# A change to a kernel

A Trainium2 kernel in raw Bass. Each change is traced through the code before it is run; then its result is given, and at the end why.

## The inputs

From the reference program:

~~~python
kernel_name = 'mk_xattn_ffn_d2_seqx_r8_f9e1e2'
~~~

The reference program's inputs, by name, type and shape:

~~~text
x: float32 [8, 128, 256]
ctx_2048: float32 [8, 128, 256]
L0_xattn_theta_w: float32 [64, 128]
L0_xattn_theta_b: float32 [64]
L0_xattn_phi_w: float32 [64, 128]
L0_xattn_phi_b: float32 [64]
L0_xattn_g_w: float32 [64, 128]
L0_xattn_g_b: float32 [64]
L0_xattn_ln_gamma: float32 [64, 256]
L0_xattn_ln_beta: float32 [64, 256]
L0_xattn_out_w: float32 [128, 64]
L0_xattn_out_b: float32 [128]
L0_ffn_w_gate: float32 [1024, 256]
L0_ffn_w_up: float32 [1024, 256]
L0_ffn_w_down: float32 [256, 1024]
L1_xattn_Wq: float32 [256, 256]
L1_xattn_bq: float32 [256]
L1_xattn_Wkv: float32 [256, 512]
L1_xattn_bkv: float32 [512]
L1_xattn_Wp: float32 [256, 256]
L1_xattn_bp: float32 [256]
L1_ffn_w1: float32 [1024, 256]
L1_ffn_b1: float32 [1024]
L1_ffn_gamma: float32 [1024]
L1_ffn_beta: float32 [1024]
L1_ffn_w2: float32 [256, 1024]
L1_ffn_b2: float32 [256]
~~~

## The kernel

This version passes the check below. Parts that the changes do not touch are left out, as marked.

~~~python
from contextlib import ExitStack
import numpy as np
import concourse.bass as bass
from concourse import mybir
ALU = mybir.AluOpType
ACT = mybir.ActivationFunctionType
AX = mybir.AxisListType
F32 = mybir.dt.float32
BF16 = mybir.dt.bfloat16
I16 = mybir.dt.int16
U8 = mybir.dt.uint8
I32 = mybir.dt.int32
F16 = mybir.dt.float16
P = 128
T = 8
NP = T // 2
D = 256
F = 1024
# ... lines 19 to 25 stand in the diff
SLOT = 64
EPS = 1e-5
QMIN = 1e-8
LN255 = float(np.log(255.0))
# ... lines 30 to 44 left out
T_BANK, D_BANK, N_BANK, Q_BANK = 4, 5, 7, 6
# ... lines 46 to 54 left out
LAST_BANKS = (1, 2)
WIDE_BANK = (4, 2)
PAIR_BANK = (0, 2, 4, 6)
CTX_BANK = (6, 7, 6, 7)
# ... lines 59 to 65 stand in the diff
def gate_held_by(n):
    return max((m for m in range(n) if set(GATE_UP_BANKS[m]) & set(GATE_UP_BANKS[n])), default=None)
def projected_at(u):
    t, r = divmod(u - PROJ_LAG, H)
# ... lines 70 to 75 left out
def turned_by_tensor(w):
    return sum(by_tensor(i) for i in range(w + 1))
def turned_by_dma(w):
    return sum(not by_tensor(i) for i in range(w % R_RING, w + 1, R_RING))
# ... lines 80 to 92 left out
def build(nc, x, ctx_in, att_w, out_w, gam_bet, cols, ident, hada, blk, rows, wide_rows, w_gate, w_up, w_down,
          wq, wkv, wp, w1, w2, out):
    with ExitStack() as stack:
# ... lines 96 to 111 left out
        idh = sb("idh", [P, P], F16)
        one16 = sb("one16", [P, P], F16)
        shift = sb("shift", [P, 1])
        unshift = sb("unshift", [P, 1])
        h128 = sb("h128", [P, 3 * P])
# ... lines 117 to 135 left out
        am, amr, sd, fac, ymx, ycl, yrc, yqs, ydq, nmr = (small[:, i, :] for i in range(10))
# ... lines 137 to 154 left out
        inter = rb[:, 0:8192].rearrange("p (v c n) -> p v c n", v=2, c=FC)
        mixed = rb[:, 8192:12288].rearrange("p (c n) -> p c n", c=FC)
        mixes = [ra[:, 4096:8192].rearrange("p (c n) -> p c n", c=FC), mixed]
# ... lines 158 to 189 left out
        y8 = sB[:, :].bitcast(U8).rearrange("p (b n two) -> p b n two", b=2, two=2)[:, :, :, 0]
        y16 = sB[:, :].bitcast(F16).rearrange("p (b n) -> p b n", b=2)
# ... lines 192 to 213 left out
        ps = stack.enter_context(nc.psum_tensor("ps", [P, 8 * 512], F32))
        def bank(b, n=1):
            return ps[:, b * 512:(b + n) * 512]
        def bank16(b):
            return bank(b).bitcast(BF16)
        def half_bank(b):
            return bank(b).bitcast(F16)
# ... lines 221 to 234 left out
        dve_link = sem("dve_link")
        pool_link = sem("pool_link")
        ln_stats, ln_rstd, ln_out, ln_by_act = sem("ln_stats"), sem("ln_rstd"), sem("ln_out"), sem("ln_by_act")
        w_abs, w_tot, w_scale, w_int, w_tern = (sem(n) for n in ("w_abs", "w_tot", "w_scale", "w_int", "w_tern"))
# ... lines 239 to 243 left out
        c_t, c_t_sb, k_ps, k_hat, k_hi, k_three, k_tr, k_tr_sb = (
            sem(n) for n in ("c_t", "c_t_sb", "k_ps", "k_hat", "k_hi", "k_three", "k_tr", "k_tr_sb"))
# ... lines 246 to 254 left out
        gu_ps, g_scaled, g_silu, gu_out, mixed_to = (
            sem(n) for n in ("gu_ps", "g_scaled", "g_silu", "gu_out", "mixed_to"))
        y_ps, y_scale, y_int, y_tr, y_tr_sb, dn_ps, x2_done, y_zero, c1_ps, c1_sb = (
            sem(n) for n in ("y_ps", "y_scale", "y_int", "y_tr", "y_tr_sb", "dn_ps", "x2_done", "y_zero", "c1_ps", "c1_sb"))
# ... lines 259 to 275 left out
        c_d = ctx_in.rearrange("b p d -> p b d")
        o_d = out.rearrange("b p d -> p b d")
        w_d = [w_gate, w_up, w_down, w1, w2]
# ... lines 279 to 289 stand in the diff
            return buf[:, 2 * j:2 * j + 2, :]
        block = stack.enter_context(nc.Block())
        @block.sync
        def _(sp):
# ... lines 294 to 301 left out
            sp.dma_start(h128[:, :], hada).then_inc(ld_const, 16)
# ... lines 303 to 343 left out
        def _(pool):
            link_n = [0]
            def link(ins):
                link_n[0] += 1
                ins.then_inc(pool_link, 1)
                pool.wait_ge(pool_link, link_n[0])
            def rsqrt(src, tmp, dst, n, done):
                link(nc.gpsimd.tensor_scalar(tmp, src, EPS, 1.0, ALU.add, ALU.mult))
                nc.gpsimd.tensor_tensor(dst, tmp, mhalf[:, 0:n], ALU.pow).then_inc(done, 1)
# ... lines 353 to 359 left out
            nc.gpsimd.memset(shift[:, :], SHIFT)
# ... lines 361 to 371 left out
            def x_plus_ctx(j):
                pool.wait_ge(ld_x[j], 16)
                pool.wait_ge(ld_c[j], 16)
                nc.gpsimd.tensor_tensor(pair(xc, j), pair(xs, j), pair(cx, j), ALU.add).then_inc(xc_set, 1)
# ... lines 376 to 382 left out
            def k_parts(j):
# ... lines 384 to 387 left out
                link(nc.gpsimd.tensor_tensor(r3, h3, v[:, :, 0, :], ALU.subtract))
                link(nc.gpsimd.tensor_copy(v[:, :, 1, :], r3))
                nc.gpsimd.tensor_tensor(v[:, :, 2, :], r3, v[:, :, 1, :], ALU.subtract).then_inc(k_three, 1)
            def ln_and_shift(j):
                pool.wait_ge(ln_stats, NP + j + 1)
                c = slice(2 * j, 2 * j + 2)
                link(nc.gpsimd.tensor_scalar(ve[:, 1, c], mv[:, 1, c, 1], EPS, 1.0, ALU.add, ALU.mult))
# ... lines 395 to 405 left out
            ln_and_shift(1)
            k_parts(2)
            ln_and_shift(2)
# ... lines 409 to 417 stand in the diff
                pool.wait_ge(x2_done, 2 * j + 2)
                pool.wait_ge(ld_row, 16)
                nc.gpsimd.tensor_tensor(pair(x1, j), pair(x2, j),
                                        rowv["bp"].unsqueeze(1).to_broadcast([P, 2, D]), ALU.add).then_inc(x2b, 1)
            def x2_rstd_and_shift(j):
                pool.wait_ge(ln_stats, 2 * NP + j + 1)
                c = slice(2 * j, 2 * j + 2)
                link(nc.gpsimd.tensor_scalar(ve[:, 2, c], mv[:, 2, c, 1], EPS, 1.0, ALU.add, ALU.mult))
# ... lines 426 to 435 left out
            def x3_b2(t):
                pool.wait_ge(x3_done, t + 1)
                nc.gpsimd.tensor_tensor(x1[:, t, :], x3[:, t, :], rowv["b2"], ALU.add).then_inc(x3b, 1)
            def b1_part(step, piece):
# ... lines 440 to 447 left out
                elif step in (2, 5):
                    ins = nc.gpsimd.tensor_tensor(x, rowv["b1"][:, c] if step == 2 else x, y, ALU.add)
# ... lines 450 to 455 left out
            def inverse_part(step, tiles):
                if step == 0:
                    pool.wait_ge(tok_inv, NP + tiles.stop // 2)
                    pool.wait_ge(w_scale, W1 + 1)
                    link(nc.gpsimd.tensor_scalar(isd[:, tiles], amr[:, tiles], wrec[:, W1:W1 + 1], 127.0, ALU.mult, ALU.mult))
                if step == 1:
                    link(nc.gpsimd.tensor_copy(apart[:, tiles, 0:3], isd[:, tiles].unsqueeze(2).to_broadcast([P, tiles.stop - tiles.start, 3])))
                if step == 2:
                    link(nc.gpsimd.tensor_tensor(ires[:, tiles], isd[:, tiles], apart[:, tiles, 0], ALU.subtract))
                if step == 3:
                    link(nc.gpsimd.tensor_copy(apart[:, tiles, 3:5], ires[:, tiles].unsqueeze(2).to_broadcast([P, tiles.stop - tiles.start, 2])))
                if step == 4:
                    link(nc.gpsimd.tensor_tensor(ires[:, tiles], ires[:, tiles], apart[:, tiles, 3], ALU.subtract))
                if step == 5:
                    nc.gpsimd.tensor_copy(apart[:, tiles, 5], ires[:, tiles]).then_inc(a_parts, 1)
            def bias(u):
                t, h = divmod(u, H)
                pool.wait_ge(s_max, u + 1)
                nc.gpsimd.tensor_scalar(eb[:, u % 3:u % 3 + 1], nm[:, u % 3:u % 3 + 1], sq[:, t, h:h + 1],
                                        LN255, ALU.mult, ALU.add).then_inc(s_bias, 1)
            for u in range(U + 3):
                if u < U:
                    bias(u)
# ... lines 479 to 482 left out
                if projected_at(u - 3) is not None:
                    x3_b2(projected_at(u - 3))
                tl = projected_at(u - 2)
                if tl is not None and tl % 2 == 1:
# ... lines 487 to 495 left out
            def f_rstds(t):
                pool.wait_ge(f_sq, t + 1)
                c = slice(t, t + 1)
                link(nc.gpsimd.tensor_scalar(fvar[:, c], fsq[:, c], 1.0 / F, EPS, ALU.mult, ALU.add))
# ... lines 500 to 506 left out
            def last_ln_and_shift():
                pool.wait_ge(ln_stats, 4 * NP)
                link(nc.gpsimd.tensor_scalar(ve[:, 3, last_pair], mv[:, 3, last_pair, 1], EPS, 1.0, ALU.add, ALU.mult))
# ... lines 510 to 535 left out
        def _(act):
            A = nc.scalar.activation
# ... lines 538 to 541 left out
            nc.scalar.activation(idh[:, :], idf[:, :], ACT.Copy).then_inc(idb_set, 1)
            def thph_out(j):
# ... lines 544 to 546 left out
                A(thph[:, j, 0:D], b[:, 0:D], ACT.Identity, bias=col[:, 0:1])
                A(thph[:, j, D:2 * D], b[:, D:2 * D], ACT.Identity, bias=col[:, 1:2]).then_inc(a_thph_sb, 1)
            def exps(j):
# ... lines 550 to 552 left out
                for i in range(4):
                    ins = A(prob[:, j % 2, D * i:D * i + D], bank(PAIR_BANK[j], 2)[:, D * i:D * i + D], ACT.Exp,
                            bias=nmax[:, j, i:i + 1], accum_out=psm[:, j, i:i + 1])
                ins.then_inc(a_exp, 1)
            def pT_out(j):
# ... lines 558 to 560 left out
                A(probT[:, j % 2, :], bank(PAIR_BANK[j], 2), ACT.Copy).then_inc(a_pT_sb, 1)
            def tx_out(j):
                act.wait_ge(a_tx, j + 1)
                A(tx[:, j, :], bank(PAIR_BANK[j])[:, 0:D], ACT.Identity,
                  bias=col[:, 2:3]).then_inc(a_tx_sb, 1)
            def w_sums(i):
                act.wait_ge(ld_w[i], 16)
                A(tern[:, i, :], wslot(i), ACT.Abs, accum_out=wsum[:, i:i + 1]).then_inc(w_abs, 1)
            def w_round(i):
                act.wait_ge(w_scale, i + 1)
                if i >= 1:
                    act.wait_ge(w_tern, i)
                A(wint[:, :], wslot(i), ACT.Identity, scale=wrec[:, i:i + 1]).then_inc(w_int, 1)
            def ctxT_out(j):
                act.wait_ge(c_t, j + 1)
                A(ctxT[:, :, D * j:D * j + D], bank(CTX_BANK[j]).rearrange("p (c n) -> p c n", c=2),
                  ACT.Copy).then_inc(c_t_sb, 1)
            def k_high(j):
                act.wait_ge(k_hat, j + 1)
                if j >= 2:
                    act.wait_ge(k_tr, 2 * (j - 1))
                act.wait_ge(k_zero, 2)
                v = k3[j % 2].rearrange("p (a s d) -> p a s d", s=4, d=HD)
                A(v[:, :, 0, :], kh.rearrange("p (a d) -> p a d", d=HD), ACT.Copy).then_inc(k_hi, 1)
            def kT_out(t):
                act.wait_ge(k_tr, t + 1)
                A(kT[:, :, P * t:P * t + P], bank16(K_TR_BANK).rearrange("p (j n) -> p j n", j=H // 2),
                  ACT.Copy).then_inc(k_tr_sb, 1)
            def vT_out(c, hf):
                act.wait_ge(v_ps, 2 * c + hf + 1)
                A(vT[:, c, 512 * hf:512 * hf + 512], bank(V_BANK), ACT.Identity,
                  bias=col[:, 4 + c:5 + c]).then_inc(v_sb, 1)
            def v_round(c):
# ... lines 594 to 596 left out
                A(v8[:, c, :], vT[:, c, :], ACT.Identity, bias=shift[:, :], scale=va[:, 2, c:c + 1]).then_inc(v_q, 1)
            def v_out(c):
                act.wait_ge(v_tr, c + 1)
                A(vq[:, :, P * c:P * c + P], bank(V_TR_BANK).bitcast(I16).rearrange("p (t n) -> p t n", t=T),
                  ACT.Identity, bias=unshift[:, :]).then_inc(v_tr_sb, 1)
            def relu(j):
                act.wait_ge(a_aff, j + 1)
                A(hh[:, j, :], tx[:, j, :], ACT.Relu).then_inc(a_h, 1)
            def x1_normalise(j):
                act.wait_ge(ln_rstd, NP + j + 1)
                for t in (2 * j, 2 * j + 1):
                    ins = A(xn[:, t, :], x1[:, t, :], ACT.Identity, bias=nmr[:, t:t + 1], scale=rstd[:, 1, t:t + 1])
                ins.then_inc(ln_by_act, 1)
            def x1_round(j):
# ... lines 611 to 614 left out
                for i in range(2):
                    t = 2 * j + i
                    ins = A(x8[:, j % 2, D * i:D * i + D], xn[:, t, :], ACT.Identity, bias=shift[:, :],
                            scale=amr[:, t:t + 1])
                ins.then_inc(xq_done, 1)
            def x1T_out(j):
                act.wait_ge(xq_tr, j + 1)
                A(xqT[:, :, D * j:D * j + D],
                  bank(XQ_BANK)[:, 0:D].bitcast(I16).rearrange("p (c n) -> p c n", c=2),
                  ACT.Identity, bias=unshift[:, :]).then_inc(xq_tr_sb, 1)
            def sB_out(j):
                act.wait_ge(sb_ps, j + 1)
                A(sB[:, D * j:D * j + D], bank(SCALE_BANK)[:, 0:D], ACT.Identity,
                  scale=wmean[:, GATE:GATE + 1]).then_inc(sb_done, 1)
            def silu(n):
                act.wait_ge(g_scaled, n + 1)
                if n >= 2:
                    act.wait_ge(gu_out, n - 1)
                A(sl[:, n % 2, :], gs[:, n % 2, :], ACT.Silu).then_inc(g_silu, 1)
            def y_round(t):
                act.wait_ge(y_scale, t + 1)
# ... lines 636 to 642 stand in the diff
            thph_out(0)
            thph_out(1)
            thph_out(2)
            exps(0)
            ctxT_out(2)
            w_sums(0)
# ... lines 649 to 651 left out
            w_sums(1)
# ... lines 653 to 675 left out
            w_round(0)
# ... lines 677 to 684 left out
            w_round(1)
# ... lines 686 to 703 left out
            x1_round(3)
            silu(3)
            kT_out(7)
            sB_out(3)
# ... lines 708 to 715 stand in the diff
                  ACT.Copy).then_inc(n_tr_sb, 1)
            def x2_normalise(j):
                act.wait_ge(ln_rstd, 2 * NP + j + 1)
                for t in (2 * j, 2 * j + 1):
                    ins = A(xn[:, t, :], x2[:, t, :], ACT.Identity, bias=nmr[:, t:t + 1], scale=rstd[:, 2, t:t + 1])
                ins.then_inc(ln_by_act, 1)
            def q_copies(j):
# ... lines 723 to 725 left out
                for i in range(2):
                    A(q4[j % 2][:, F * i:F * i + F].rearrange("p (a s d) -> p a s d", s=4, d=HD),
                      ki[:, D * i:D * i + D].rearrange("p (a d) -> p a d", d=HD).unsqueeze(2).to_broadcast([P, H, 4, HD]),
                      ACT.Copy).then_inc(q_four, 1)
            def yT_out(t):
# ... lines 731 to 733 left out
                A(yTi[:, t % 2, :], bank(T_BANK).bitcast(I32), ACT.Copy).then_inc(y_tr_sb, 1)
            def qT_out(t):
                act.wait_ge(q_tr, t + 1)
                A(qT[:, t, :, :], bank16(N_BANK).rearrange("p (j n) -> p j n", j=H // 2),
                  ACT.Copy).then_inc(q_tr_sb, 1)
            def o_out(t):
# ... lines 740 to 742 left out
                A(oT[:, t % 2, :, :], bank(7)[:, 0:D].rearrange("p (c n) -> p c n", c=2),
                  ACT.Copy).then_inc(o_tr_sb, 1)
            def move(w):
# ... lines 746 to 748 left out
                A(rT[w % R_RING].bitcast(I32), bank(7).bitcast(I32), ACT.Copy).then_inc(s_moved, 1)
            def attention(u):
                if u < U:
# ... lines 752 to 760 left out
                    A(esc[u % E_RING], bank(2 * (u % 3), 2), ACT.Exp, bias=eb[:, u % 3:u % 3 + 1], scale=sq[:, t, h:h + 1],
                      accum_out=es[:, t % 2, h:h + 1]).then_inc(s_exp, 1)
                w = u - MOVE_LAG
                if 0 <= w < U - 1 and by_tensor(w):
                    move(w)
# ... lines 766 to 777 stand in the diff
            y_round(3)
            yT_out(3)
            w_round(4)
            x2_normalise(0)
# ... lines 782 to 818 left out
            def gelu(t):
                act.wait_ge(f_ps, t + 1)
                act.wait_ge(f_sd, t // 2 + 1)
                A(hw[t], bank(WIDE_BANK[t % 2], 2), ACT.Gelu, scale=sd[:, t:t + 1],
                  accum_out=fsum[:, t:t + 1]).then_inc(f_gelu, 1)
            def f_squares(t):
# ... lines 825 to 827 left out
                A(squares, hw[t], ACT.Square, bias=fneg[:, t:t + 1], accum_out=fsq[:, t:t + 1]).then_inc(f_sq, 1)
            def f_round(t):
# ... lines 830 to 832 left out
                A(yi[:, t % 2, :], hw[t], ACT.Identity, bias=shift[:, :], scale=yrc[:, t:t + 1]).then_inc(f_int, 1)
            def fT_out(t):
# ... lines 835 to 837 left out
                A(fTi[:, t % 2, :], bank(t % 2).bitcast(I32), ACT.Copy).then_inc(f_tr_sb, 1)
            def last_f_round():
                act.wait_ge(f_scale, T)
                A(yi[:, 1, 0:HF], hw[T - 1][:, 0:HF], ACT.Identity, bias=shift[:, :],
                  scale=yrc[:, T - 1:T]).then_inc(f_int, 1)
            def last_normalise():
                act.wait_ge(ln_rstd, 4 * NP)
                for t in (T - 2, T - 1):
                    ins = A(xn[:, t, :], x3[:, t, :], ACT.Identity, bias=nmr[:, t:t + 1], scale=rstd[:, 3, t:t + 1])
                ins.then_inc(ln_by_act, 1)
            def last_round():
                act.wait_ge(tok_inv, 2 * NP)
                for i in range(2):
                    t = T - 2 + i
                    ins = A(xqi[:, 1, D * i:D * i + D], xn[:, t, :], ACT.Identity, scale=amr127[:, t:t + 1])
# ... lines 853 to 877 left out
        def _(dve):
            V = nc.vector
            link_n = [0]
            def link(ins):
                link_n[0] += 1
                ins.then_inc(dve_link, 1)
                dve.wait_ge(dve_link, link_n[0])
            def ln_statistics(stage_i, j, src):
                for t in (2 * j, 2 * j + 1):
                    ins = V.bn_stats(st[:, t, 0, :], src[:, t, :])
# ... lines 888 to 891 left out
            def ln_apply(stage_i, j, src):
                dve.wait_ge(ln_rstd, NP * stage_i + j + 1)
                for t in (2 * j, 2 * j + 1):
                    ins = V.tensor_scalar(xn[:, t, :], src[:, t, :], mv[:, stage_i, t, 0:1],
                                          rstd[:, stage_i, t:t + 1], ALU.subtract, ALU.mult)
# ... lines 897 to 900 left out
            def a_maximum(j):
                dve.wait_ge(a_sc, j + 1)
                V.tensor_reduce(nmax[:, j, :], bank(PAIR_BANK[j], 2).rearrange("p (i n) -> p i n", i=4), AX.X,
# ... lines 904 to 911 left out
            def a_moments(j):
# ... lines 913 to 916 left out
                V.scalar_tensor_tensor(out=mvt[:, j, 1:2], in0=m, scalar=m, in1=mvt[:, j, 1:2],
                                       op0=ALU.mult, op1=ALU.add).then_inc(a_mom, 1)
            def a_variance(j):
# ... lines 920 to 923 left out
                V.tensor_tensor(s[:, 1:2], s[:, 1:2], s[:, 2:3], ALU.subtract).then_inc(a_var, 1)
            def a_affine(j):
# ... lines 926 to 928 left out
                link(V.scalar_tensor_tensor(out=hh[:, j, :], in0=tx[:, j, :], scalar=s[:, 0:1],
                                            in1=gb[:, 0, :], op0=ALU.subtract, op1=ALU.mult))
                V.scalar_tensor_tensor(out=tx[:, j, :], in0=hh[:, j, :], scalar=s[:, 3:4],
                                       in1=gb[:, 1, :], op0=ALU.mult, op1=ALU.add).then_inc(a_aff, 1)
            def a_residual(j):
                dve.wait_ge(a_w, j + 1)
                dve.wait_ge(xc_set, j + 1)
                V.scalar_tensor_tensor(out=pair(x1, j), in0=bank(PAIR_BANK[j]).rearrange("p (b n) -> p b n", b=2),
                                       scalar=col[:, 3:4], in1=pair(xc, j), op0=ALU.add,
                                       op1=ALU.add).then_inc(a_x1, 1)
            def quantise_rows(psum, bias, factor, scale, out_i):
                link(V.tensor_tensor(kb.rearrange("p (b n) -> p b n", b=2), psum.rearrange("p (b n) -> p b n", b=2),
                                     bias.unsqueeze(1).to_broadcast([P, 2, D]), ALU.add))
                kb3 = kb.rearrange("p (a d) -> p a d", d=HD)
                link(V.tensor_reduce(ka[:, :], kb3, AX.X, ALU.max, apply_absolute_value=True))
# ... lines 944 to 949 left out
            def k_quant(j):
                dve.wait_ge(k_ps, j + 1)
                k3d = bank(K_BANK).rearrange("p (a d) -> p a d", d=HD)
                link(V.tensor_reduce(ka[:, :], k3d, AX.X, ALU.max, apply_absolute_value=True))
# ... lines 954 to 961 left out
            def v_scale(c):
                dve.wait_ge(v_sb, 2 * c + 2)
                link(V.tensor_reduce(va[:, 0, c:c + 1], vT[:, c, :], AX.X, ALU.max, apply_absolute_value=True))
                link(V.tensor_scalar(va[:, 1, c:c + 1], va[:, 0, c:c + 1], 1.0 / 127.0, QMIN, ALU.mult, ALU.max))
# ... lines 966 to 972 stand in the diff
                dve.wait_ge(w_int, i + 1)
                dst = tern[:, i, :].bitcast(F16) if i in (DOWN, W2) else tern[:, i, :]
                V.tensor_scalar(dst, wint[:, :], 1.0, -1.0, ALU.min, ALU.max).then_inc(w_tern, 1)
            def token_maxima(j, n):
# ... lines 977 to 982 left out
                V.tensor_reduce(am[:, 2 * j:2 * j + 2], pair(xn, j), AX.X, ALU.max,
                                apply_absolute_value=True).then_inc(tok_max, 1)
# ... lines 985 to 1079 left out
            w_clip(0)
            v_scale(1)
            a_affine(3)
            w_clip(1)
# ... lines 1084 to 1088 left out
            def g_scale(n):
                hf, c = divmod(n, FC)
                dve.wait_ge(gu_ps, n + 1)
                dve.wait_ge(sb_done, 2 * hf + 2)
                if n >= 2:
                    dve.wait_ge(g_silu, n - 1)
                V.tensor_tensor(gs[:, n % 2, :], bank(GATE_UP_BANKS[n][0]), sB[:, 512 * hf:512 * hf + 512],
                                ALU.mult).then_inc(g_scaled, 1)
            def gu_product(n):
                hf, c = divmod(n, FC)
                dve.wait_ge(g_silu, n + 1)
                if n == 4:
                    dve.wait_ge(v_tr, 2)
# ... lines 1102 to 1114 stand in the diff
                    V.tensor_tensor(dst[:, :, 1], src[:, :, 0], src[:, :, 1], ALU.subtract).then_inc(mixed_to, 1)
            g_scale(0)
            g_scale(1)
            gu_product(0)
# ... lines 1119 to 1127 left out
            g_scale(5)
            gu_product(4)
            for n in range(6, 2 * FC + 2):
                if n < 2 * FC:
# ... lines 1132 to 1145 stand in the diff
                V.tensor_scalar(yqs[:, c], yrc[:, c], fac[:, c], 128.0, ALU.mult, ALU.mult).then_inc(y_scale, 1)
            def y_residual(t):
                dve.wait_ge(dn_ps, t + 1)
                V.scalar_tensor_tensor(out=x2[:, t, :], in0=bank(D_BANK)[:, 0:D], scalar=ydq[:, t:t + 1],
                                       in1=x1[:, t, :], op0=ALU.mult, op1=ALU.add).then_inc(x2_done, 1)
            def q_quant4(j):
# ... lines 1152 to 1154 left out
                quantise_rows(bank(Q_BANK), rowv["bq"], 0.25, sq[:, 2 * j:2 * j + 2, :].rearrange("p t h -> p (t h)"),
# ... lines 1156 to 1172 left out
            def o_residual(t):
                dve.wait_ge(p_ps, t + 1)
                dve.wait_ge(x2b, t // 2 + 1)
                V.tensor_tensor(x3[:, t, :], bank(7)[:, D:2 * D], x1[:, t, :], ALU.add).then_inc(x3_done, 1)
            def token_scale(j):
                tj = slice(2 * j, 2 * j + 2)
                V.tensor_scalar(sd[:, tj], am[:, tj], wmean[:, W1:W1 + 1], 1.0 / 127.0, ALU.mult,
                                ALU.mult).then_inc(f_sd, 1)
            def attention(u):
                if u < U:
# ... lines 1183 to 1185 left out
                    V.tensor_reduce(nm[:, u % 3:u % 3 + 1], bank(2 * (u % 3), 2), AX.X, ALU.max,
# ... lines 1187 to 1191 left out
                if projected_at(u) is not None:
                    o_residual(projected_at(u))
                for step in range(2, 9):
                    tl = projected_at(u - step)
                    if tl is None or tl % 2 == 0:
# ... lines 1197 to 1214 left out
                ln_statistics(2, j, x2)
            def down_correction():
                dve.wait_ge(c1_ps, 1)
                V.tensor_scalar(corr1[0:1, :], bank(D_BANK)[0:1, 0:D], -SHIFT / FP16_UNIT, None, ALU.mult).then_inc(c1_sb, 1)
# ... lines 1219 to 1239 stand in the diff
            w_clip(3)
            scale_wp()
            y_scales(4)
            y_residual(2)
            w_clip(4)
# ... lines 1245 to 1273 left out
            def f_centre(t):
                dve.wait_ge(f_mean, t + 1)
                V.scalar_tensor_tensor(out=centred[t % 2], in0=hw[t], scalar=fneg[:, t:t + 1], in1=rowv["gamma"],
                                       op0=ALU.add, op1=ALU.mult).then_inc(f_centred, 1)
            def f_scales(t):
# ... lines 1279 to 1281 left out
                link(V.scalar_tensor_tensor(out=hw[t], in0=centred[t % 2], scalar=frs[:, c], in1=rowv["beta"],
                                            op0=ALU.mult, op1=ALU.add))
                link(V.tensor_reduce(ymx[:, c], hw[t], AX.X, ALU.max, apply_absolute_value=True))
                V.tensor_scalar(ycl[:, c], ymx[:, c], 1.0 / 127.0, EPS / 127.0, ALU.mult, ALU.max).then_inc(f_limit, 1)
                dve.wait_ge(f_limit, t + 1)
                V.reciprocal(yrc[:, c], ycl[:, c]).then_inc(f_scale, 1)
            def f_residual(t):
# ... lines 1289 to 1291 left out
                V.scalar_tensor_tensor(out=xn[:, t, :], in0=bank(6 + t % 2)[:, 0:D],
                                       scalar=fac[:, t:t + 1], in1=x1[:, t, :], op0=ALU.mult,
                                       op1=ALU.add).then_inc(f_out, 1)
            def last_f_round():
# ... lines 1296 to 1298 left out
                V.tensor_scalar(yi[:, 1, HF:F], hw[T - 1][:, HF:F], yrc[:, T - 1:T], SHIFT, ALU.mult,
                                ALU.add).then_inc(f_int, 1)
# ... lines 1301 to 1350 left out
        def _(pe):
            M = nc.tensor.matmul
            TR = nc.tensor.transpose
# ... lines 1354 to 1449 left out
            def v_project(c, hf):
# ... lines 1451 to 1454 left out
                else:
                    pe.wait_ge(v_sb, 2 * c + hf)
# ... lines 1457 to 1491 left out
            def k_transposes(t):
# ... lines 1493 to 1498 left out
                head_transposes(t, k3[(t // 2) % 2], bank16(K_TR_BANK), k_tr)
            def w_total(i, b):
                pe.wait_ge(w_abs, i + 1)
                M(b[:, i:i + 1], ones[:, :], wsum[:, i:i + 1], start=True, stop=True).then_inc(w_tot, 1)
            def keep_busy(n):
                for i in range(n):
                    M(bank(SPARE_BANK)[:, 0:P], one16[:, :], one16[:, :], start=True, stop=True)
# ... lines 1506 to 1545 left out
            w_total(0, bank(SUM_BANK))
# ... lines 1547 to 1551 left out
            w_total(1, bank(SUM_BANK))
# ... lines 1553 to 1562 left out
            token_transposes(0, 0, half_bank(XQ_BANK)[:, 0:512])
            def gate_up(n):
                hf, c = divmod(n, FC)
# ... lines 1566 to 1580 left out
                if gate_held_by(n) is not None:
                    pe.wait_ge(gu_out, gate_held_by(n) + 1)
                for w, b in zip((GATE, UP), GATE_UP_BANKS[n]):
                    for k in range(2):
                        ins = M(bank(b), tern[:, w, F * k + P * c:F * k + P * c + P],
                                xqT[:, k, 512 * hf:512 * hf + 512], start=(k == 0), stop=(k == 1))
                ins.then_inc(gu_ps, 1)
            token_transposes(1, 1, half_bank(XQ_BANK)[:, 0:512])
# ... lines 1589 to 1592 left out
            token_transposes(2, 2, half_bank(XQ_BANK)[:, 0:512])
            gate_up(2)
            k_transposes(7)
            gate_scale(3)
# ... lines 1597 to 1615 stand in the diff
                pe.wait_ge(shift_set, 1)
                w = tern[:, i, :].bitcast(F16)
                for c in range(FC):
                    ins = M(bank(b)[0:1, 0:D], one16[:, 0:1], w[:, D * c:D * c + D], start=(c == 0), stop=(c == FC - 1))
                ins.then_inc(done, 1)
            def y_transposes(t):
                pe.wait_ge(y_int, t + 1)
# ... lines 1623 to 1629 stand in the diff
                w = tern[:, DOWN, :].bitcast(F16)
                pe.wait_ge(y_tr_sb, t + 1)
                if t >= 1:
                    pe.wait_ge(x2_done, t)
                else:
                    pe.wait_ge(c1_sb, 1)
                M(b, one16[0:1, :], corr1[0:1, :], start=True, stop=False)
                for c in range(FC):
                    ins = M(b, yT16[:, t % 2, P * c:P * c + P], w[:, D * c:D * c + D], start=False, stop=(c == FC - 1))
# ... lines 1639 to 1648 stand in the diff
                    pe.wait_ge(n_tr_sb, in_n_bank[0])
                if in_n_bank[1] > 0:
                    pe.wait_ge(q_tr_sb, in_n_bank[1])
            def n_transposes(j):
                pe.wait_ge(ln_by_act, NP + j + 1)
                n_bank_read()
                for c in range(2):
                    for i in range(2):
                        ins = TR(bank(N_BANK)[:, D * c + P * i:D * c + P * i + P], xn[:, 2 * j + i, P * c:P * c + P],
# ... lines 1658 to 1660 left out
            def q_project(j):
# ... lines 1662 to 1667 left out
                for i in range(2):
                    t = 2 * j + i
                    for k in range(2):
                        ins = M(bank(Q_BANK)[:, D * i:D * i + D], xn3T[:, k, P * t:P * t + P], wqs[:, k, :],
# ... lines 1672 to 1676 left out
                head_transposes(t, q4[(t // 2) % 2], bank16(N_BANK), q_tr)
                in_n_bank[1] += 1
            def scores(u):
                t, h = divmod(u, H)
# ... lines 1681 to 1687 stand in the diff
                if u >= 3:
                    pe.wait_ge(s_exp, u - 2)
                for hf in range(2):
                    ins = M(bank(2 * (u % 3) + hf), qz[t % 2][:, h // 2, h % 2, :], kT[:, h // 2, 512 * hf:512 * hf + 512],
                            start=True, stop=True)
                ins.then_inc(s_ps, 1)
            def round_transposes(u):
# ... lines 1695 to 1700 left out
                for c in range(T):
                    ins = TR(half_bank(7)[:, P * c:P * c + P], esc[u % E_RING].bitcast(F16)[:, P * c:P * c + P],
                             idh[:, :])
                ins.then_inc(s_tr, 1)
            def attend(u):
# ... lines 1706 to 1714 left out
                for c in range(T):
                    ins = M(bank(6)[:, HD * h:HD * h + HD], rT[u % R_RING][:, P * c:P * c + P],
                            vq[:, c, HD * h:HD * h + HD], start=(c == 0), stop=(c == T - 1))
                ins.then_inc(s_av, 1)
            def o_transposes(t):
                pe.wait_ge(o_norm, t + 1)
                pe.wait_ge(s_moved, turned_by_tensor(min(H * (t + 1) + O_TR_LAG - TR_LAG, U - 1)))
                for c in range(2):
                    ins = TR(bank(7)[:, P * c:P * c + P], osb[:, t, P * c:P * c + P], idf[:, :])
                ins.then_inc(o_tr, 1)
            def o_project(t, k):
                if k == 0:
                    pe.wait_ge(o_tr_sb, t + 1)
                ins = M(bank(7)[:, D:2 * D], oT[:, t % 2, k, :], wps[:, k, :], start=(k == 0), stop=(k == 1))
                if k == 1:
                    ins.then_inc(p_ps, 1)
            def inverse_transposes(n):
                pe.wait_ge(a_parts, 1 if n < 2 else 2)
                src = apart[:, 0:4, :] if n == 0 else apart[:, 4:8, :]
                TR(inverse_bank(n), src.rearrange("p t n -> p (t n)"), idb[:, :]).then_inc(a_tr, 1)
            def widen(t):
# ... lines 1736 to 1742 left out
                for hf in range(2):
                    b = bank(WIDE_BANK[t % 2] + hf)
                    M(b, aT[r, g, :], bpart[r, 512 * hf:512 * hf + 512], start=True, stop=False)
                    for k in range(2):
                        ins = M(b, xqT[:, k, P * t:P * t + P],
                                tern[:, W1, F * k + 512 * hf:F * k + 512 * hf + 512], start=False, stop=(k == 1))
                ins.then_inc(f_ps, 1)
            def f_transposes(t):
# ... lines 1751 to 1753 left out
                for c in range(FC):
                    ins = TR(half_bank(t % 2)[:, P * c:P * c + P], fi16[:, t % 2, P * c:P * c + P], idh[:, :])
                ins.then_inc(f_tr, 1)
            def last_transposes():
# ... lines 1758 to 1761 left out
                for i, b in enumerate(LAST_BANKS):
                    for c in range(FC // 2):
                        k = FC // 2 * i + c
                        ins = TR(half_bank(b)[:, P * c:P * c + P], fi16[:, t % 2, P * k:P * k + P], idh[:, :])
                    ins.then_inc(f_tr, 1)
            def last_down():
# ... lines 1768 to 1771 left out
                M(b, one16[0:1, :], corr2[0:1, :], start=True, stop=False)
                for c in range(FC):
                    if c % (FC // 2) == 0:
                        pe.wait_ge(f_tr_sb, t + 1 + c // (FC // 2))
                    ins = M(b, fT16[:, t % 2, P * c:P * c + P], w[:, D * c:D * c + D], start=False, stop=(c == FC - 1))
                ins.then_inc(f_dn, 1)
            def f_down(t):
                b = bank(6 + t % 2)[:, 0:D]
                w = tern[:, W2, :].bitcast(F16)
                if t >= 2:
                    pe.wait_ge(f_out, t - 1)
                M(b, one16[0:1, :], corr2[0:1, :], start=True, stop=False)
                pe.wait_ge(f_tr_sb, t + 1)
# ... lines 1785 to 1803 stand in the diff
            y_down(2)
            hadamard(5)
            n_transposes(0)
            y_down(3)
            q_project(0)
            y_transposes(4)
            hadamard(6)
            y_transposes(5)
            n_transposes(1)
            y_down(4)
            hadamard(7)
            q_transposes(0)
            q_project(1)
            y_transposes(6)
            q_transposes(1)
            y_down(5)
            y_transposes(7)
# ... lines 1821 to 1839 left out
            for u in range(9, U + AV_LAG):
# ... lines 1841 to 1855 left out
                if boundary_at(u, O_TR_LAG) is not None:
                    o_transposes(boundary_at(u, O_TR_LAG))
                for k in range(2):
                    if boundary_at(u, O_PROJ_LAG + k) is not None:
# ... lines 1860 to 1943 left out
~~~

## The check

Each version is built for the chip and then run in the instruction-level simulator with its race detector on. The run must end, and the outputs must be finite and agree with the reference within bounds. A version can fail by a data race, a semaphore race, a deadlock, NaN or inf, wrong values, a read of memory that it has not written, or a refusal by the build. The simulator fills memory that was never written with NaN and refuses most reads of bytes that still belong to an earlier tile.

## Change 1, to the kernel above

~~~diff
--- before.py
+++ after.py
@@ -19,7 +19,7 @@
 HF = F // 2
 FC = F // P
 L = 64
-MIX_LEVELS = (2, 3)
+POOL_MIXES = 6
 H = 16
 HD = D // H
 NK = T * P
@@ -59,7 +59,8 @@
 K_BANK, K_TR_BANK, V_BANK, V_TR_BANK = 1, 3, 5, 7
 SUM_BANK, SCALE_BANK, XQ_BANK = 0, 2, 4
 GATE_UP_BANKS = ((5, 7), (0, 6), (5, 7), (0, 6), (5, 7), (0, 6), (1, 3), (5, 7),
-                 (4, 6), (0, 2), (1, 3), (5, 7), (4, 6), (0, 2), (5, 7), (1, 3))
+                 (4, 6), (0, 2), (1, 3), (5, 7), (4, 6), (0, 2), (1, 3), (5, 7))
+Y_BANK = (0, 2, 6, 0, 2, 0, 2, 0)
 SPARE_BANK = 5
 ROWS = ["bq", "bk", "bp", "b2"]
 WIDE_ROWS = ["b1", "gamma", "beta"]
@@ -279,11 +280,15 @@
         GATE, UP, DOWN, W1, W2 = range(5)
         def tokens(n):
             return x16[:, n % 2, :] if n < NP else xq4[:, n - NP, :]
-        def mixing(hf, level):
-            src = (inter[:, hf, :, :], mixed, inter[:, hf, :, :])[level]
-            dst = (mixed, (mixes[0], inter[:, 1, :, :])[hf], mixes[hf])[level]
+        def mixing(level):
+            src = (inter[:, 1, :, :], mixed, inter[:, 1, :, :])[level]
+            dst = (mixed, inter[:, 1, :, :], mixes[1])[level]
             split = dict(b=2, c=FC >> (level + 1))
             return tuple(v.rearrange("p (a b c) n -> p a b (c n)", **split) for v in (src, dst))
+        def y_place(t, c):
+            return P * (2 * (c % 4) + c // 4 if t < T // 2 else c)
+        def y_before(t):
+            return max((m for m in range(t) if Y_BANK[m] == Y_BANK[t]), default=None)
         def wslot(i):
             return stage[:, i % 2, :]
         def pair(buf, j):
@@ -409,9 +414,27 @@
             latent_rstd(3)
             k_parts(3)
             ln_and_shift(3)
+            def mix_pair(c):
+                if c == 0:
+                    pool.wait_ge(k_tr, T)
+                pool.wait_ge(gu_out, c + 2)
+                nc.gpsimd.tensor_tensor(mixed[:, c, :], inter[:, 0, c, :], inter[:, 0, c + 1, :], ALU.add)
+                nc.gpsimd.tensor_tensor(mixed[:, c + 1, :], inter[:, 0, c, :], inter[:, 0, c + 1, :],
+                                        ALU.subtract).then_inc(mixed_to, 1)
+            def mix_four(c, pairs_done):
+                pool.wait_ge(mixed_to, pairs_done)
+                a, b = mixed[:, c:c + 2, :], mixed[:, c + 2:c + 4, :]
+                nc.gpsimd.tensor_tensor(mixes[0][:, c:c + 2, :], a, b, ALU.add)
+                nc.gpsimd.tensor_tensor(mixes[0][:, c + 2:c + 4, :], a, b, ALU.subtract).then_inc(mixed_to, 1)
+            mix_pair(0)
+            mix_pair(2)
+            mix_pair(4)
+            mix_four(0, 3)
+            mix_pair(6)
+            mix_four(4, 5)
             pool.wait_ge(g_scaled, 2 * FC)
             nc.gpsimd.memset(sB[:, :], 0.0).then_inc(y_zero, 1)
-            pool.wait_ge(mixed_to, 1)
+            pool.wait_ge(mixed_to, POOL_MIXES)
             nc.gpsimd.memset(rb[:, 0:2048], 0.0).then_inc(qz_zero, 1)
             link(nc.gpsimd.memset(apart[:, :, :], 0.0))
             def x2_bp(j):
@@ -636,7 +659,7 @@
                 act.wait_ge(y_zero, 1)
                 if t >= 2:
                     act.wait_ge(y_tr, t - 1)
-                A(y8[:, t % 2, :], bank(2 * (t % 2), 2), ACT.Identity, bias=shift[:, :],
+                A(y8[:, t % 2, :], bank(Y_BANK[t], 2), ACT.Identity, bias=shift[:, :],
                   scale=yqs[:, t:t + 1]).then_inc(y_int, 1)
             ctxT_out(0)
             ctxT_out(1)
@@ -708,8 +731,8 @@
             x1T_out(3)
             for n in range(4, 2 * FC):
                 silu(n)
-                if n in (FC + 1, FC + 2):
-                    w_sums(2 + n - FC - 1)
+                if n in (FC + 1, FC + 4):
+                    w_sums(2 + (n - FC) // 3)
             def n_out(j):
                 act.wait_ge(n_tr, j + 1)
                 A(xn3T[:, :, D * j:D * j + D], bank(N_BANK).rearrange("p (c n) -> p c n", c=2),
@@ -766,12 +789,12 @@
                 tp = boundary_at(u, O_OUT_LAG)
                 if tp is not None:
                     o_out(tp)
+            w_round(2)
             y_round(0)
             y_round(1)
-            w_round(2)
             yT_out(0)
+            w_sums(4)
             yT_out(1)
-            w_sums(4)
             y_round(2)
             w_round(3)
             yT_out(2)
@@ -966,7 +989,7 @@
                 V.reciprocal(va[:, 2, c:c + 1], va[:, 1, c:c + 1]).then_inc(v_inv, 1)
             def w_scales(i):
                 dve.wait_ge(w_tot, i + 1)
-                b = bank((SUM_BANK, SUM_BANK, T_BANK, D_BANK, Q_BANK)[i])
+                b = bank((SUM_BANK, SUM_BANK, T_BANK, T_BANK, Q_BANK)[i])
                 link(V.tensor_scalar(wmean[:, i:i + 1], b[:, i:i + 1], 1.0 / (D * F), EPS, ALU.mult, ALU.max))
                 V.reciprocal(wrec[:, i:i + 1], wmean[:, i:i + 1]).then_inc(w_scale, 1)
             def w_clip(i):
@@ -1102,13 +1125,12 @@
                 if n == FC:
                     dve.wait_ge(k_tr, T)
                 V.tensor_tensor(inter[:, hf, c, :], bank(GATE_UP_BANKS[n][1]), sl[:, n % 2, :], ALU.mult).then_inc(gu_out, 1)
-            def mix(hf, level, op):
-                n = MIX_LEVELS[0] * hf + level
+            def mix(level, op):
                 if op == 0 and level == 0:
-                    dve.wait_ge(gu_out, FC * (hf + 1))
-                if op == 0 and n >= 1:
-                    dve.wait_ge(mixed_to, n)
-                src, dst = mixing(hf, level)
+                    dve.wait_ge(gu_out, 2 * FC)
+                if op == 0:
+                    dve.wait_ge(mixed_to, POOL_MIXES + level)
+                src, dst = mixing(level)
                 if op == 0:
                     V.tensor_tensor(dst[:, :, 0], src[:, :, 0], src[:, :, 1], ALU.add)
                 else:
@@ -1132,14 +1154,10 @@
                     g_scale(n)
                 if n > 6:
                     gu_product(n - 2)
-                if n in (FC + 1, FC + 4):
-                    mix(0, (n - FC) // 3, 0)
-                if n in (FC + 2, FC + 5):
-                    mix(0, (n - FC - 1) // 3, 1)
             def y_scales(t):
                 dve.wait_ge(y_ps, t + 1)
                 c = slice(t, t + 1)
-                link(V.tensor_reduce(ymx[:, c], bank(2 * (t % 2), 2), AX.X, ALU.max, apply_absolute_value=True))
+                link(V.tensor_reduce(ymx[:, c], bank(Y_BANK[t], 2), AX.X, ALU.max, apply_absolute_value=True))
                 link(V.tensor_scalar(ycl[:, c], ymx[:, c], fac[:, c], EPS, ALU.mult, ALU.max))
                 V.tensor_scalar(ydq[:, c], ycl[:, c], wmean[:, DOWN:DOWN + 1], FP16_UNIT / 128.0, ALU.mult, ALU.mult)
                 link(V.reciprocal(yrc[:, c], ycl[:, c]))
@@ -1219,21 +1237,21 @@
             def w2_correction():
                 dve.wait_ge(c2_ps, 1)
                 V.tensor_scalar(corr2[0:1, :], bank(N_BANK)[0:1, 0:D], -SHIFT / FP16_UNIT, None, ALU.mult).then_inc(c2_sb, 1)
-            mix(1, 0, 0)
-            mix(1, 0, 1)
             w_scales(2)
             w_scales(3)
+            mix(0, 0)
+            mix(0, 1)
             y_scales(0)
+            w_clip(2)
             y_scales(1)
-            mix(1, 1, 0)
-            mix(1, 1, 1)
-            w_clip(2)
+            mix(1, 0)
+            mix(1, 1)
             y_scales(2)
             down_correction()
             y_scales(3)
             y_residual(0)
-            mix(1, 2, 0)
-            mix(1, 2, 1)
+            mix(2, 0)
+            mix(2, 1)
             y_residual(1)
             x2_statistics(0)
             w_scales(4)
@@ -1597,19 +1615,20 @@
             gate_up(3)
             token_transposes(3, 3, half_bank(XQ_BANK)[:, 0:512])
             def hadamard(t):
-                hf = t // 4
-                if t % 4 == 0:
-                    pe.wait_ge(mixed_to, sum(MIX_LEVELS[:hf + 1]))
-                if t >= 2:
-                    pe.wait_ge(y_int, t - 1)
-                y = bank(2 * (t % 2), 2)
-                m = mixes[hf][:, :, P * (t % 4):P * (t % 4) + P]
-                for c in range(FC):
-                    if MIX_LEVELS[hf] == 3:
+                if t % (T // 2) == 0:
+                    pe.wait_ge(mixed_to, POOL_MIXES + 3 * (t // (T // 2)))
+                if y_before(t) is not None:
+                    pe.wait_ge(y_int, y_before(t) + 1)
+                y = bank(Y_BANK[t], 2)
+                m = mixes[t // 4][:, :, P * (t % 4):P * (t % 4) + P]
+                if t < T // 2:
+                    for c in range(4):
+                        for k in range(2):
+                            ins = M(y[:, 2 * P * c:2 * P * c + 2 * P], m[:, 4 * k + c, :], h128[:, P * k:P * k + 2 * P],
+                                    start=(k == 0), stop=(k == 1))
+                else:
+                    for c in range(FC):
                         ins = M(y[:, P * c:P * c + P], m[:, c, :], h128[:, 0:P], start=True, stop=True)
-                    else:
-                        ins = M(y[:, 2 * P * (c // 2):2 * P * (c // 2) + 2 * P], m[:, c, :],
-                                h128[:, P * (c % 2):P * (c % 2) + 2 * P], start=(c % 2 == 0), stop=(c % 2 == 1))
                 ins.then_inc(y_ps, 1)
             def column_sums(i, b, done):
                 pe.wait_ge(w_tern, i + 1)
@@ -1623,7 +1642,7 @@
                 if t >= 1:
                     pe.wait_ge(y_tr_sb, t)
                 for c in range(FC):
-                    ins = TR(half_bank(T_BANK)[:, P * c:P * c + P], y16[:, t % 2, P * c:P * c + P], idh[:, :])
+                    ins = TR(half_bank(T_BANK)[:, P * c:P * c + P], y16[:, t % 2, y_place(t, c):y_place(t, c) + P], idh[:, :])
                 ins.then_inc(y_tr, 1)
             def y_down(t):
                 b = bank(D_BANK)[:, 0:D]
@@ -1639,10 +1658,9 @@
                 ins.then_inc(dn_ps, 1)
             for n in range(4, 2 * FC):
                 gate_up(n)
-            pe.wait_ge(gu_out, 2 * FC - 2)
-            pe.wait_ge(g_scaled, 2 * FC - 1)
+            pe.wait_ge(g_scaled, 2 * FC - 3)
             w_total(DOWN, bank(T_BANK))
-            w_total(W1, bank(D_BANK))
+            w_total(W1, bank(T_BANK))
             in_n_bank = [0, 0]
             def n_bank_read():
                 if in_n_bank[0] > 0:
@@ -1681,7 +1699,7 @@
                 if h == 0:
                     pe.wait_ge(q_pad[t % 2], 32 * (t // 2 + 1))
                 if u < 2:
-                    pe.wait_ge(y_int, T - 1 + u)
+                    pe.wait_ge(y_int, T - u)
                 if u == 2:
                     pe.wait_ge(y_tr_sb, T)
                     pe.wait_ge(x2_done, T)
@@ -1785,19 +1803,20 @@
                 for c in range(FC):
                     ins = M(b, fT16[:, t % 2, P * c:P * c + P], w[:, D * c:D * c + D], start=False, stop=(c == FC - 1))
                 ins.then_inc(f_dn, 1)
-            pe.wait_ge(g_scaled, 2 * FC)
+            pe.wait_ge(g_scaled, 2 * FC - 1)
             hadamard(0)
+            pe.wait_ge(gu_out, 2 * FC - 1)
+            hadamard(1)
             pe.wait_ge(gu_out, 2 * FC)
-            hadamard(1)
+            hadamard(2)
             pe.wait_ge(w_scale, 4)
             y_transposes(0)
-            hadamard(2)
             hadamard(3)
             y_transposes(1)
             column_sums(DOWN, D_BANK, c1_ps)
             y_down(0)
+            y_transposes(2)
             w_total(W2, bank(Q_BANK))
-            y_transposes(2)
             y_down(1)
             y_transposes(3)
             hadamard(4)
~~~

### Trace

1. The hunks, in order.
 - `MIX_LEVELS` goes and `POOL_MIXES = 6` comes. The last two entries of `GATE_UP_BANKS` swap: n=14 is (1,3), n=15 is (5,7). `Y_BANK` is new.
 - `mixing(level)` covers the second half only. `y_place` and `y_before` are new.
 - Pool gets `mix_pair` and `mix_four`, writing `mixed` and `mixes[0]` and raising `mixed_to`. Its later wait becomes 6.
 - ACT: `y_round` uses `Y_BANK`, `w_sums(3)` moves to n=12, `w_round(2)` and `w_sums(4)` move earlier.
 - DVE: `w_scales(3)` reads bank 4, first-half mixes go, the tail is reordered.
 - PE: a new `hadamard`, permuted `y_transposes`, W1's total in bank 4, new waits in `scores` and before the hadamards, and `w_total(W2)` after `y_transposes(2)`.

2. Values of the first half. `mix_pair(c)` gives sum and difference of neighbours c, c+1. `mix_four(0)` combines blocks 0:2 with 2:4, `mix_four(4)` blocks 4:6 with 6:8. The stride-4 level falls to PE: for c=0, `m[:, 0, :]` meets `h128[:, 0:256]` and `m[:, 4, :]` meets `h128[:, 128:384]`. The old code used the same two slices as plus/plus and plus/minus. Output c thus fills places 2c and 2c+1 with blocks c and c+4. `y_place` gives c=0→0, c=3→6P, c=4→P, c=7→7P, which undoes it. The levels commute, so the natural order results. The maximum in `y_scales` ignores order. Each 256-column group lies within a bank and finishes before the next `start`, so cleared bits hurt nothing.

3. Counts of `mixed_to`. Pool issues pair 0, 2, 4 (3), then `mix_four(0, 3)` (4), pair 6 (5), `mix_four(4, 5)` (6). Waits 3 and 5 each ask for everything Pool has issued so far. DVE waits 6, 7, 8 and reaches 9; DVE cannot add before 6. `hadamard(0)` waits 6 and `hadamard(4)` waits 6+3=9. No foreign increment can fill any of these waits.

4. Pool reads and writes. `mix_pair(0)` waits `gu_out` 2 and reads inter blocks 0, 1; pair 6 waits 8 for blocks 6, 7. The skill page on GPSIMD warns that consecutive Pool instructions are no barrier across cores. These are elementwise on equal partitions, and each dependent read follows a semaphore wait. Are older tenants of `mixed` gone? `k_tr` 8 covers the k transposes, and no V transpose is printed after `k_transposes(7)` on PE; the full layout is not printed. `mixes[0]` is first written after `gu_out` 6, later than `gate_up(5)`, token transposes and `x1T_out(3)`. The memset of `rb[:, 0:2048]` waits 6, so inter blocks 0 to 3 are read. DVE overwrites `mixed` only after 6.

5. Hadamard banks. For t=0, banks 0 and 1 were gates of n=13 and n=14: `g_scaled` 15 closes both. For t=1, banks 2 and 3 were ups of 13 and 14: `gu_out` 15. For t=2, banks 6 and 7 were ups of 12 and 15: `gu_out` 16. `y_before`: t=3→0 waits `y_int` 1, t=4→1 waits 2, t=5→3 waits 4, t=6→4 waits 5, t=7→5 waits 6. `scores(0)` needs t=7's banks, `y_int` 8; `scores(1)` needs t=6's, `y_int` 7. `T - u` gives exactly that.

6. Other banks. `gate_up(14)` is held by 10, `gate_up(15)` by 11, both computed from the table. `column_sums` in bank 5 needs gate 15 read; `gu_out` 16 stands before it. `w_total(W2, bank(6))` would hit `hadamard(2)`'s data, but `y_transposes(2)` just before waits `y_int` 3, after both readers.

7. Bank 4. `w_total(DOWN)` needs gate 12 read, `g_scaled` 13 = `2 * FC - 3`. Both totals now lie there, in columns 2 and 3. Can `w_total(W1)` write while `w_scales(2)` reads? DVE waits only `w_tot` 3, and no printed wait forces the fourth total first. The bytes are disjoint, but the Trainium skill's PSUM page says a TensorE write and a VectorE read of one bank and quadrant collide if simultaneous. In time: ACT runs `w_sums(3)` after `silu(12)`, then silu 13, 14, 15. `w_scales(2)` follows `gu_product(15)`, which needs `g_silu` 16. So `w_abs` 4 precedes the read by three silus, and PE by then only has `gate_up(15)`, held by `gu_out` 12, ahead of the totals. A simultaneous access is very unlikely, though a checker ordering whole banks purely by semaphores would object. `y_transposes(0)` waits `w_scale` 4, which closes both reads. This place stays a residual risk.

8. Progress. DVE: `w_scales(3)` needs only `w_abs` 4. `y_scales(0)` needs `hadamard(0)`: Pool's six and `g_scaled` 15. `w_clip(2)` needs `w_round(2)`, now first on ACT, with `w_scale` 3. `y_scales(2)` needs `hadamard(2)`, ahead of `y_transposes(0)`. `column_sums` needs `w_tern` 3, given by `w_clip(2)`; `down_correction` follows it. `y_transposes(2)` needs `y_round(2)`, behind `w_sums(4)` and `yT_out(1)`; the load for slot 0 can follow `w_int` 3. `y_down(1)` needs `x2_done` 1, behind `y_scales(3)` and `hadamard(3)`, issued earlier. `hadamard(4)` needs `mix(2, ·)`, after `y_residual(0)`. No cycle appears.

9. ACT moves. n=9 gives `w_sums(2)`, n=12 gives 2+4//3=3. `w_round(2)` keeps its `w_tern` 2 wait for `wint`; `w_round(3)` waits `w_tern` 3. `y_zero` still gates `y_round`, and Pool reaches it since its mixes need only `gu_out` 8.

10. Weighing: arithmetic, counts and progress all close. The riskiest new Pool access, `mixed` under `mix_pair(0)`, is closed by `pool.wait_ge(k_tr, T)` as far as printed. The shared bank 4 for two totals is the one unordered pair, on disjoint columns and far apart in time. The forecast is a pass, with a bank race as the chief alternative.

Verdict before the run: it passes the check (chance of passing: 70 in 100).

### Result

The version failed with a data race.

~~~text
PsumBankConflict: PSUM bank conflict (core 0): DVE READ(ps) and the earlier PE WRITE(ps) both use PSUM bank 4, partitions 0-31, and nothing orders them: the earlier instruction is PE instruction #368 and engine DVE is only synchronized with PE instructions through #367.
Prior Instruction I-3760 :  PE Matmult wait:S[w_abs]>=4 out=[dt.float32@ps_set+2051:[[4096, 128], [1, 1]]] in=[dt.float32@wsum_set+3:[[5, 128], [1, 1]], dt.float32@ones_set:[[128, 128], [1, 128]]] start_tensor_calc=True stop_tensor_calc=True tile_size=(128, 128) tile_position=(0, 0)  update:S[w_tot]++1
Current Instruction I-2353 : DVE TensorScalarPtr wait:S[w_tot]>=3 out=[dt.float32@wmean_set+2:[[5, 128], [1, 1]]] in=[dt.float32@ps_set+2050:[[4096, 128], [1, 1]], 0.000003814697265625, 0.00001] op0=AluOpType.mult reverse0=False op1=AluOpType.max reverse1=False apply_transpose=False is_tensor_scalar_addr=False is_scalar_tensor_tensor=False is_tensor_tensor_scan=False negate_second_output=False  update:S[dve_link]++1
~~~

## Trying a fix

Step 7 found it: I-3760, PE #368 (`w_abs` 4, column 2051), is `w_total(W1)`; I-2353, waiting `w_tot` 3 and reading column 2050, is `w_scales(2)`. The shared `T_BANK` set it off. DVE must wait for `w_tot` 4, keeping the bank and PE's early totals.

~~~diff
--- before.py
+++ after.py
@@ -989,5 +989,5 @@
                 V.reciprocal(va[:, 2, c:c + 1], va[:, 1, c:c + 1]).then_inc(v_inv, 1)
             def w_scales(i):
-                dve.wait_ge(w_tot, i + 1)
+                dve.wait_ge(w_tot, W1 + 1 if i == DOWN else i + 1)
                 b = bank((SUM_BANK, SUM_BANK, T_BANK, T_BANK, Q_BANK)[i])
                 link(V.tensor_scalar(wmean[:, i:i + 1], b[:, i:i + 1], 1.0 / (D * F), EPS, ALU.mult, ALU.max))
~~~

With `w_tot` 4, both totals precede either read of bank 4, and `y_transposes(0)` still waits for `w_scale` 4. No cycle appears: `w_sums(3)` follows `silu(12)`, and PE needs only `gu_out` 12 for `gate_up(15)`, all before `w_scales(2)`. The fifth `w_tot` increment follows the counted four on PE. The main risk is a fault hidden behind this one, perhaps an earlier tenant of `mixes[0]` or an unprinted wait. Chance of passing: 77 in 100.

The patched version passed the check.

The check passes, so the bank conflict is gone and none was hidden behind it in this run; the patched version was not run on a chip. The patch cures the fault and gives up the overlap of `w_scales(2)` with the W1 total. The forecast's "PE needs only `gu_out` 12" guesses at lines left out of `gate_up`, and `w_total(DOWN)` also waits for `g_scaled` 13. No printed line shows another place to mend.

## Why change 1 failed

The rule decides the case: accesses by two engines to one PSUM bank and quadrant must be ordered, even at disjoint addresses. The Trainium skill's PSUM page gives the same rule. Before change 1 the W1 total went to `D_BANK`, so the reads of the DOWN and W1 totals each found their own bank and `i + 1` was enough for them.

On a chip a simultaneous write and read of the bank raises `PSUM_COLLISION` and may give wrong data. Whether these two would meet is not run. PE has two small matmuls left after `gate_up(15)`, while DVE must first do `g_scale(15)`, await the silu and do `gu_product(15)`, so overlap looks unlikely, though nothing forbids it.

The trace in hindsight. Step 7 found the exact pair and wrote "no printed wait forces the fourth total first", then set it aside as "very unlikely" on timing and called it "a residual risk". Step 10 repeated "the one unordered pair, on disjoint columns and far apart in time" and forecast a pass. It called the pair unordered, yet let distance in time and disjoint columns weigh in place of an order.

The check lists a data race as a failure. The order through ACT that step 7 used reaches only `w_abs` 4, which releases the W1 matmul but does not show it complete. `g_scale(15)` ties DVE to `gate_up(15)`, which PE issues before both totals. The patched version differs only in the count of this wait, and it passes.

Step 8 says `w_scales(3)` "needs only `w_abs` 4"; its wait is on `w_tot` 4, which also needs both totals on PE. Step 9 says that Pool's mixes "need only `gu_out` 8"; `mix_pair(0)` also waits for `k_tr` 8, as step 4 notes. The bank counts of steps 5 and 6 recount correctly.

To carry over. When a change moves a second matmul result into a PSUM bank and quadrant that another engine reads, check that each write there is ordered with each read, whatever columns they touch: either the reader's semaphore count covers the write, or the write waits for the read. An estimate that the accesses lie far apart in time is no order.
